# A change to a kernel

A Trainium2 kernel in raw Bass. Each change is traced through the code before it is run; then its result is given, and at the end why.

## The inputs

From the reference program:

~~~python
kernel_name = 'mk_adj_preln_d1_adj_r2_b2a7dd'
_drawn_inputs = setup_inputs
def setup_inputs(seed: int=0):
    np.random.seed(seed)
    _w = jnp.asarray
    def _rec_inputs():
        import jax
        import jax.numpy as jnp
        _gk = jax.random.key(seed)
        x = 7.22e-05 + 1 * jax.random.normal(jax.random.fold_in(_gk, 1), (4096, 512), jnp.float32)
        _a = jax.random.bernoulli(jax.random.fold_in(_gk, 2), 0.00195312, (4096, 4096))
        _a = jnp.logical_or(_a, jnp.swapaxes(_a, -1, -2))
        _a = jnp.logical_or(_a, jnp.eye(4096, dtype=bool))
        _af = _a.astype(jnp.float32)
        adj = _af
        return (x, adj)
    x, adj = _rec_inputs()
    def _L0_gnn_setup():
        import jax, jax.numpy as jnp
        import numpy as np
        N = 4096
        D = 512
        key = jax.random.key(seed)
        ks = jax.random.split(key, 13)
        w_scale = 1.0 / np.sqrt(D)
        inp = {'query': jax.random.normal(ks[0], (N, D), dtype=jnp.float32), 'key': jax.random.normal(ks[1], (N, D), dtype=jnp.float32), 'value': jax.random.normal(ks[2], (N, D), dtype=jnp.float32), 'adj_matrix': jax.random.randint(ks[3], (N, N), 0, 2).astype(jnp.float32), 'Wq': jax.random.normal(ks[4], (D, D), dtype=jnp.float32) * w_scale, 'bq': jax.random.normal(ks[5], (D,), dtype=jnp.float32) * 0.01, 'Wk': jax.random.normal(ks[6], (D, D), dtype=jnp.float32) * w_scale, 'bk': jax.random.normal(ks[7], (D,), dtype=jnp.float32) * 0.01, 'Wv': jax.random.normal(ks[8], (D, D), dtype=jnp.float32) * w_scale, 'bv': jax.random.normal(ks[9], (D,), dtype=jnp.float32) * 0.01, 'Wm': jax.random.normal(ks[10], (D, D), dtype=jnp.float32) * w_scale, 'bm': jax.random.normal(ks[11], (D,), dtype=jnp.float32) * 0.01}
        return inp
    _L0_gnn_all = _L0_gnn_setup()
    _L0_gnn_in = {k: v for k, v in _L0_gnn_all.items() if k in ('key', 'value', 'Wq', 'bq', 'Wk', 'bk', 'Wv', 'bv', 'Wm', 'bm')}
    del _L0_gnn_all
    return {'x': x, 'adj': adj, 'L0_gnn_key': _L0_gnn_in['key'], 'L0_gnn_value': _L0_gnn_in['value'], 'L0_gnn_Wq': _L0_gnn_in['Wq'], 'L0_gnn_bq': _L0_gnn_in['bq'], 'L0_gnn_Wk': _L0_gnn_in['Wk'], 'L0_gnn_bk': _L0_gnn_in['bk'], 'L0_gnn_Wv': _L0_gnn_in['Wv'], 'L0_gnn_bv': _L0_gnn_in['bv'], 'L0_gnn_Wm': _L0_gnn_in['Wm'], 'L0_gnn_bm': _L0_gnn_in['bm']}
def setup_inputs(seed=0):
    import zlib
    import numpy as np
    out = dict(_drawn_inputs(seed))
    spreads = {}
    factors = {'L0_gnn_bq': 64.0, 'L0_gnn_bk': 64.0, 'L0_gnn_bv': 6.089, 'L0_gnn_bm': 5.69}
    for name, (base, spread) in spreads.items():
        noise = np.random.default_rng([zlib.crc32(name.encode()), seed]).standard_normal(out[name].shape)
        drawn = base * np.exp(spread * noise) if base else spread * noise
        out[name] = jnp.asarray(drawn.astype(out[name].dtype))
    for name, factor in factors.items():
        out[name] = (out[name] * factor).astype(out[name].dtype)
    return out
~~~

## The kernel

This version passes the check below. Parts that the changes do not touch are left out, as marked.

~~~python
import concourse.bass as bass
from concourse import mybir
from contextlib import ExitStack
def adjacency_attention(nc, x, adj, key, value, Wq, bq, Wk, bk, Wv, bv, Wm, bm, out):
    fp32 = mybir.dt.float32
    fp16 = mybir.dt.float16
    bf16 = mybir.dt.bfloat16
    i32 = mybir.dt.int32
    ALU = mybir.AluOpType
    ACT = mybir.ActivationFunctionType
    X = mybir.AxisListType.X
    ABSMAX = bass.bass_isa.ReduceOp.absmax
# ... lines 13 to 16 left out
    CW = 512
    CM = CW // P
    NC = M // CW
    NB = N // P
    STEPS = NB * NC
    PASS = 2 * NC
    NPASS = STEPS // PASS
    LAG_P = 9
    LAG_V = 11
    NPAIR = NC // 2
# ... lines 27 to 31 left out
    PSCALE = 16384.0
# ... lines 33 to 35 left out
    with ctx:
        def sb(name, shape, dt=fp32):
# ... lines 38 to 50 left out
        qT = sb("qT", [P, 2, 2, ND, P], fp16)
        pT = sb("pT", [P, 2, 2, CM, P], fp16)
        ph = sb("ph", [P, 2, CW], fp16)
        row = sb("row", [P, 2, D], fp16)
        drop = sb("drop", [P, CW])
# ... lines 56 to 59 left out
        early = sb("early", [P, CW // 2])
# ... lines 61 to 78 left out
        OWN = 3
        unit = sb("unit", [P, OWN, NPAIR])
# ... lines 81 to 88 left out
        S = [bank("S0"), bank("S1")]
# ... lines 90 to 110 left out
        ROUND = {0: [W[0], O[0], O[1], S[0]], 1: [W[0], O[0], O[1], S[0]], 2: [W[0], O[0], O[1], S[1]]}
        B_BANKS = [M1, W[0], O[1], M0]
        def bank_of(n):
            if FILLS[n] == "B":
                return B_BANKS[n - FILLS.index("B")]
# ... lines 116 to 138 left out
        def k_pair(g, half, s, n=1):
            at = (g * 2 + half) * ND * CW + s * CW
            return Kbuf[:, :].bitcast(fp16)[:, at:at + n * CW]
# ... lines 142 to 151 left out
            at = (2 * j + half) * D
            return Vbuf[:, :].bitcast(fp16)[:, at:at + D]
        FIRST_ORDER, SECOND_ORDER = [0, 1, 5, 7, 4, 3, 6, 2], [4, 2, 5, 3, 6, 0, 7, 1]
        FIRST_PROBS, SECOND_PROBS = [2, 3, 4, 5, 6, 7, 0, 1], [6, 7, 2, 3, 0, 1, 4, 5]
# ... lines 156 to 167 stand in the diff
            return (FIRST_ORDER if j % PASS < NC else SECOND_ORDER)[j % NC]
        def probs_group_at(i, j):
            if isinstance(i, int) and i + j // PASS <= 0:
                return j % NC
            return (FIRST_PROBS if j % PASS < NC else SECOND_PROBS)[j % NC]
        def tile_of(i, j):
            return z_slot(j // NC % 2, group_at(i, j))
        def probs_of(i, u):
            return z_slot(u // NC % 2, probs_group_at(i, u))
        def ring(q, h, s):
            at = UNIT * 2 * ND * CW + (q * 4 + h * 2 + s) * CW
            return Kbuf[:, :].bitcast(fp16)[:, at:at + CW]
        def ring_slot(q):
            at = UNIT * 2 * ND * CW + q * 4 * CW
            return Kbuf[:, :].bitcast(fp16)[:, at:at + 4 * CW]
        def z_slot(p, g):
            return Zbuf[:, p, g * CW:(g + 1) * CW]
# ... lines 185 to 187 left out
        mixes = Zbuf[:, 0, 2 * CW:4 * CW]
        qS = ring_slot(MIX_Q).rearrange("p (h s n) -> p h s n", h=2, s=2 * ND)
        XF = M0
        LATE = [W[0], S[0], S[1]]
        CHAIN = {"T1": 3, "T2": 2, "T4": 2, "T3": 3}
        PIECES = [(w, t, s) for w in range(NU) for s in range(2) for t in CHAIN]
        HEAD = {1: (1, 2, 3, 4, 4, 5), 2: (8, 9, 10, 11, 11, 12), 3: (14, 15, 16, 17, 17, 18),
                4: (21, 22, 23, 24, 24, 25), 5: (29, 30, 31, 32, 32, 33), 6: (37, 38, 39, 40, None, 41)}
        def chain_before(m):
            return sum(CHAIN[t] for _, t, _ in PIECES[:m])
# ... lines 198 to 256 left out
        scores_done = sem("scores_done")
        z1_ready = sem("z1_ready")
        abs_ready = sem("abs_ready")
        drop_ready = sem("drop_ready")
# ... lines 261 to 264 left out
        pT_in = [sem(f"pT_in{s}") for s in range(2)]
        pT_spare = [sem(f"pT_spare{s}") for s in range(2)]
        last_row, last_T, last_hi, last_lo = sem("last_row"), sem("last_T"), sem("last_hi"), sem("last_lo")
        p_hi = sem("p_hi")
        p_lo = sem("p_lo")
        pv_done = sem("pv_done")
        split_seen, slot_seen = sem("split_seen"), sem("slot_seen")
# ... lines 272 to 275 left out
        kb_stored, kt_stored = sem("kb_stored"), sem("kt_stored")
        kept_in, kr_in = sem("kept_in"), {q: sem(f"kr_in{q}") for q in RING_Q}
        x_step, kt_hi, kt_lo = sem("x_step"), sem("kt_hi"), sem("kt_lo")
        s_steps, s_made, s_hi, s_ready = sem("s_steps"), sem("s_made"), sem("s_hi"), sem("s_ready")
        p1_mm, unit_mm, p1_ready, mixed, y_ready = sem("p1_mm"), sem("unit_mm"), sem("p1_ready"), sem("mixed"), sem("y_ready")
# ... lines 281 to 285 left out
        def wait(eng, s, v):
            if not (isinstance(v, int) and v <= 0):
                eng.wait_ge(s, v)
        class Step:
            def __init__(self, i, j):
                self.t, self.j, self.c, self.p = PASS * i + j, j, j % NC, (j // NC) % 2
                self.b = 2 * i + j // NC
                fixed = isinstance(i, int)
                t, b = (self.t, self.b) if fixed else (PASS + j, 2 + j // NC)
                late = fixed and i > 0
                self.has_scores = not late or t < STEPS
                self.has_max = t >= 1 and (not late or t - 1 < STEPS)
                self.has_P = t >= LAG_P and (not late or t - LAG_P < STEPS)
                self.has_V = t >= LAG_V and (not late or t - LAG_V < STEPS)
                self.i = i
                def row_at(stage, steady):
                    if fixed and self.t < 42:
                        found = [n + 1 for n in HEAD if HEAD[n][stage] == self.t]
# ... lines 304 to 313 stand in the diff
                self.halves_q = row_at(5, j in (0, NC + 1))
                self.has_next = not late or b + 1 < NB
                self.has_exp = b >= 1 and (not late or b - 1 < NB)
                self.has_out = b >= 2 and (not late or b - 2 < NB)
                self.more_adj = not late or t + ADJ_SLOTS < STEPS
                self.more_x = self.halves_q is not None and (not late or self.halves_q < NB)
                self.pair = NPAIR * 2 * i + (j - LAG_P) // 2
                self.p_turn = PASS // 2 * i + (j - LAG_P + 1) // 2
                self.p_before = PASS // 2 * i + (j - LAG_P) // 2
                self.v_turn = PASS // 2 * i + (j - LAG_V) // 2
                self.g = group_at(i, j)
                self.in_slot = NC * (j // NC) + (self.g if fixed and i == 1 else (FIRST_PROBS, SECOND_PROBS)[j // NC].index(self.g))
                self.strassen = self.has_scores and (not fixed or i >= TWO_FROM)
                self.three = self.strassen and NU > 2 and (not fixed or i >= THREE_FROM)
                order = list(range(NU if self.three else 2)) if self.strassen else []
                firsts = {g: (w, n) for w in order for n, g in enumerate(UNITS[w])}
# ... lines 330 to 335 stand in the diff
                if self.unit is not None:
                    self.count = self.before + order.index(self.w)
                    lates = [n for n in range(NC, j) if group_at(i, n) in seconds]
                    self.y_before = 3 * self.before + (order.index(self.w) if j < NC else len(order) + len(lates))
                self.prefetch = self.strassen and (not fixed or i < NPASS - 1)
                self.making = self.t - MAKE_STEP if fixed and MAKE_STEP - 1 <= self.t < MAKE_STEP + 2 * len(PIECES) else None
                self.adj_n = (PASS // ADJ_SLOTS) * i + j // ADJ_SLOTS
        def factor_at(s, what):
            if s.three:
                found = {**KEPT_TWO, **KEPT_THREE}.get((s.w, what))
                turns, passes, loads = TURNS_THREE, s.i - THREE_FROM, {q: (THREE_FROM - TWO_FROM) * len(TURNS_TWO[q]) for q in RING_Q}
            else:
                found = KEPT_TWO.get((s.w, what))
                turns, passes, loads = TURNS_TWO, s.nth, {q: 0 for q in RING_Q}
            if found is not None:
                return found, None
            q = next(q for q in RING_Q if (s.w, what) in turns[q])
            return q, 16 * (loads[q] + len(turns[q]) * passes + turns[q].index((s.w, what)) + 1)
# ... lines 354 to 360 left out
        def second(s):
            u = s.j - LAG_P
            return u % 2 == 1 and not (isinstance(s.t, int) and s.t - LAG_P < SECOND_ROW)
        def spare(u):
            return isinstance(u, int) and u >= STEPS - NC and u // 2 % 2 == 0
        def spares(u):
            return sum(spare(k) for k in range(u % 2, u, 2)) if isinstance(u, int) else 0
        def slot_of(u, turn):
            if spare(u):
                return adjb[:, turn, :].bitcast(fp16).rearrange("p (h m n) -> p h m n", h=2, m=CM)
            return pT[:, turn, :, :, :]
        def landed(eng, u, turn, before):
            if spare(u):
                wait(eng, pT_spare[turn], 16 * (spares(u) + before))
            else:
                wait(eng, pT_in[turn], 16 * (u // 2 - spares(u) + before))
        def own(t, b):
            return isinstance(t, int) and b < OWN
        def unit_of(t, b, p, k):
            return unit[:, b, k:k + 1] if own(t, b) else common[:, 3, k:k + 1]
# ... lines 381 to 385 left out
        def rows_p(s):
            if spare(s.t - LAG_P):
                return qT[:, (s.j - LAG_P) % 2, :, :, :].rearrange("p h s n -> p h (s n)")
            return osb[:, :].bitcast(fp16).rearrange("p (h n) -> p h n", h=2) if second(s) else ph[:, :, :]
        def run(engine, step):
            for i in range(FIRST):
                for j in range(PASS):
                    step(Step(i, j))
            with engine.Fori(FIRST, NPASS - 1) as i:
                for j in range(PASS):
                    step(Step(i, j))
            for j in range(PASS):
# ... lines 398 to 402 left out
        def _(sp):
            def load_adj(b, c, slot):
                sp.dma_start(adjb[:, slot, :], adj[bass.ds(b * P, P), c * CW:(c + 1) * CW])\
# ... lines 406 to 418 left out
            def load_factor(what, q):
                sp.dma_start(ring_slot(q), kt[FACTORS.index(what), :, :]).then_inc(kr_in[q] if q in kr_in else kept_in, 16)
            def h_T(s):
                wait(sp, h_split, s.turned - 1)
                sp.sem_inc(split_seen, 1)
                wait(sp, outp_done, s.turned - 4)
                sp.sem_inc(slot_seen, 1)
# ... lines 426 to 431 left out
            sp.dma_start(Wm_sb, Wm.rearrange("(k p) d -> p k d", p=P)).then_inc(m_in, 16)
            sp.dma_start(Wv_sb, Wv.rearrange("(p k) d -> p k d", k=ND)).then_inc(wv_in, 16)
            load_values([0, 1])
# ... lines 435 to 476 stand in the diff
                        dst = kt[FACTORS.index((w, t)), :, :].rearrange("p (h s n) -> p h s n", h=2, s=2)
                        sp.wait_ge(kt_lo, s.making + 1)
                        sp.dma_start(dst[:, :, part, half * 256:(half + 1) * 256], tb[:, :, :]).then_inc(kt_stored, 16)
                if s.c == 4 and s.has_out and not last_out(s):
                    wait(sp, o_split, s.b - 1)
                    sp.sem_inc(split_seen, 1)
                    if s.has_next:
                        wait(sp, qp_done, s.b + 2)
                        sp.sem_inc(slot_seen, 1)
                    sp.dma_start_transpose(ho[:, :, :, :].rearrange("p h s n -> p (h s) n"), rows).then_inc(o_in, 16)
                if s.halves_q is not None:
                    wait(sp, q_split, s.halves_q - 1)
                    sp.sem_inc(split_seen, 1)
                    wait(sp, scores_done, NC * (s.halves_q - 2))
                    sp.sem_inc(slot_seen, 1)
                    sp.dma_start_transpose(qT[:, 1 - s.p, :, :, :].rearrange("p h s n -> p (h s) n"), rows).then_inc(q_in, 16)
# ... lines 493 to 503 left out
                if s.making is not None:
                    if s.making in range(1, 2 * 3 * NU, 2):
                        w, k = divmod(s.making // 2, 3)
                        factor, g, at = (("B11", UNITS[w][0], 0), ("B21", UNITS[w][0], 2), ("B22", UNITS[w][1], 2))[k]
                        raw = Kbuf[:, :].bitcast(fp16)[:, g * 2 * ND * CW:(g + 1) * 2 * ND * CW]\
                            .rearrange("p (h n) -> p h n", h=2)[:, :, at * CW:(at + 2) * CW]
                        sp.dma_start(kt[FACTORS.index((w, factor)), :, :].rearrange("p (h n) -> p h n", h=2), raw).then_inc(kb_stored, 16)
                if isinstance(s.t, int) and s.t in (43, 44, 45, 48):
                    k = (43, 44, 45, 48).index(s.t)
                    if k == 0:
                        sp.wait_ge(kb_stored, 16 * 3 * NU)
                        sp.wait_ge(x_step, chain_before(8))
                        sp.wait_ge(scores_done, 43)
                    sp.wait_ge(kt_stored, 16 * (28 if k == 3 else 16))
                    load_factor(list(KEPT_TWO)[k], k)
                if isinstance(s.t, int) and s.t in (49, 50):
# ... lines 520 to 526 stand in the diff
                    sp.wait_ge(kb_stored, 16 * 3 * NU)
                    sp.wait_ge(scores_done, s.t)
                    what = list(KEPT_THREE)[s.j - 10]
                    load_factor(what, KEPT_THREE[what])
# ... lines 531 to 542 left out
        def _(pool):
# ... lines 544 to 548 left out
            def identity(nth):
                pool.memset(ident[:, :], 0.0).then_inc(ident_ready, 1)
                pool.wait_ge(ident_ready, 2 * nth - 1)
# ... lines 552 to 588 left out
            def first_row_units(k):
# ... lines 590 to 592 left out
                nc.gpsimd.tensor_scalar(unit[:, 0, k:k + 1], kst[:, 5, k:k + 1], qfirst[:, 2:3], None, ALU.mult)
# ... lines 594 to 627 left out
            def row_mixes(i):
                nth = i - TWO_FROM
                for p, full in enumerate(FULLS):
                    hi, lo = [qT[:, p, h, :, :].rearrange("p s n -> p (s n)") for h in range(2)]
                    wait(pool, q_in, 16 * (2 * i + p))
                    wait(pool, p_lo, PASS * (i - 1) + NC - 2)
# ... lines 634 to 636 left out
                wait(pool, p_lo, PASS * (i - 1) + NC)
                wait(pool, s_steps, 3 * nth + 2)
                nc.gpsimd.tensor_tensor(s1, a21, a22, ALU.add).then_inc(s_steps, 1)
                wait(pool, s_steps, 3 * nth + 3)
                nc.gpsimd.tensor_tensor(s2, s1, a11, ALU.subtract).then_inc(s_made, 1)
                wait(pool, s_made, 2 * nth + 1)
                nc.gpsimd.tensor_tensor(s4, a12, s2, ALU.subtract)
                nc.gpsimd.tensor_tensor(s3, a11, a21, ALU.subtract).then_inc(s_made, 1)
            def step(s):
# ... lines 646 to 682 left out
                if isinstance(s.t, int) and s.t == STEPS - PASS:
                    pool.wait_ge(kt_stored, 16 * 2 * len(PIECES))
# ... lines 685 to 692 left out
        def _(pe):
# ... lines 694 to 734 left out
            def bank_of_next():
                before = last_in_bank(fill)
                if before is not None:
                    by_act = read_by_act(before)
                    pe.wait_ge(start_act if by_act else start_dve, reads(before, by_act))
# ... lines 740 to 792 left out
            def unread(n):
                for _ in range(n):
                    nc.tensor.matmul(S[1][:, 0:P], ident[:, :], ident[:, :], start=True, stop=True)
# ... lines 796 to 814 left out
            sum_over_partitions(S[1][:, :], sum_q).then_inc(aside_mm, 1)
# ... lines 816 to 835 left out
            def landed_factor(s, what):
                q, loads = factor_at(s, what)
                if loads is not None:
                    wait(pe, kr_in[q], loads)
                return q
            def unit_product(ps, lhs, q, start):
                for f in range(2):
                    last = split_product(ps[:, :], [lhs[:, h, f, :] for h in range(2)], [ring(q, h, f) for h in range(2)],
                                         start and f == 0, f == 1, added=not start)
                return last
            def step(s):
                if s.has_scores:
# ... lines 848 to 853 left out
                    if s.unit is None:
                        wait(pe, z1_ready, s.t - 1)
                        for f in range(ND):
                            last = split_product(S[s.j % 2][:, :], [qT[:, s.p, h, f, :] for h in range(2)],
                                                 [k_pair(s.g, h, f) for h in range(2)], f == 0, f == ND - 1)
                        last.then_inc(scores_done, 1)
# ... lines 860 to 866 stand in the diff
                        unit_product(W[0], qS[:, :, 2:4, :], factor_at(s, "T2")[0], True).then_inc(unit_mm, 1)
                        unit_product(S[s.j % 2], qS[:, :, 0:2, :], landed_factor(s, "T1"), True).then_inc(unit_mm, 1)
                    elif s.unit == 2:
                        wait(pe, z1_ready, s.t - 1)
                        unit_product(LATE[s.w], qS[:, :, 4:6, :], landed_factor(s, "T3"), True).then_inc(scores_done, 1)
                    else:
                        wait(pe, z1_ready, s.t - 1)
                        unit_product(LATE[s.w], qT[:, 1, :, 2:4, :], landed_factor(s, "T4"), False).then_inc(scores_done, 1)
# ... lines 875 to 898 left out
                if s.has_V:
                    jw = s.j - LAG_V
                    if isinstance(s.t, int) and s.t - LAG_V >= STEPS - NC:
                        landed(pe, s.t - LAG_V, jw % 2, 1)
                    else:
                        wait(pe, pT_in[jw % 2], 16 * (s.v_turn + 1))
                    if jw % NC == 0:
                        wait(pe, o_split, s.b - 2)
                        if isinstance(s.t, int) and s.t < LAG_V + PASS:
# ... lines 908 to 913 left out
                    for m in range(CM):
                        if s.unit == 0 and m == CM - 1:
                            wait(pe, p1_ready, s.count + 1)
                            unit_product(S[s.j % 2], qT[:, 0, :, 2:4, :], landed_factor(s, "B21"), False).then_inc(scores_done, 1)
                        if s.unit == 1 and m == CM - 1:
                            wait(pe, mixed, 2 * s.count + 2)
                            wait(pe, s_ready, 2 * s.nth + 2)
                            unit_product(S[s.j % 2], qS[:, :, 6:8, :], landed_factor(s, "B22"), False).then_inc(scores_done, 1)
                        tile = probs_group_at(s.i, jw) * CM + m
                        last = split_product(O[(jw // NC) % 2][:, :], [slot_of(s.t - LAG_V, jw % 2)[:, h, m, :] for h in range(2)],
                                             [v_pair(tile, h) for h in range(2)],
                                             jw % NC == 0 and m == 0, jw % NC == NC - 1 and m == CM - 1)
                    last.then_inc(pv_done, 1)
                if s.projected is not None:
                    if isinstance(s.t, int) and s.t < NC:
                        pe.wait_ge(k_small, 4 * NPAIR)
                    elif isinstance(s.t, int) and s.t < PASS:
                        pe.wait_ge(start_dve, reads(FILLS.index("B"), False))
                    project_q(s.projected, s.projected - 4)
                if s.c == 3 and s.has_out and last_out(s):
                    pe.wait_ge(ident_ready, 4)
                    pe.wait_ge(kt_lo, 2 * len(PIECES))
# ... lines 936 to 960 left out
        def _(act):
            for n, b in enumerate((bq, bk, bv)):
                act.dma_start(bias_rows[n:n + 1, :], b.rearrange("(a d) -> a d", a=1)).then_inc(b_in, 16)
            def h_T(n, out_before):
                wait(act, xT_done, n)
                wait(act, outp_done, out_before)
                nc.scalar.activation(ho[:, 0, :, :].rearrange("p s n -> p (s n)"), M0[:, :], ACT.Copy).then_inc(h_hi, 1)
            def q_high(n, p):
                wait(act, qTp_done, n)
                nc.scalar.activation(qT[:, p, 0, :, :].rearrange("p s n -> p (s n)"), M0[:, :], ACT.Copy).then_inc(q_hi, 1)
            fill = 0
            def high_of(dst, scale):
                nonlocal fill
                act.wait_ge(start_mm, fill + 1)
                nc.scalar.activation(dst, bank_of(fill)[:, :], ACT.Copy, scale=scale).then_inc(start_hi, 1)
                fill += 1
            def high_of_pair(dst, scale):
                nonlocal fill
                nc.scalar.activation(dst, pair_of_banks(fill), ACT.Copy, scale=scale).then_inc(start_hi, 2)
# ... lines 980 to 989 left out
            def square_key(g, nth):
                act.wait_ge(k_in[g], 16)
                if nth > 0:
                    act.wait_ge(k_sum, nth)
# ... lines 994 to 996 left out
            def weights_transposed():
                nonlocal fill
                act.wait_ge(k_sum, NC)
                for k in range(0, ND, 2):
                    act.wait_ge(start_mm, fill + 2)
                    nc.scalar.activation(WmT[:, k:k + 2, :].rearrange("p k d -> p (k d)"), pair_of_banks(fill), ACT.Copy).then_inc(start_act, 2)
# ... lines 1003 to 1012 left out
            def high_b_of(k):
                nonlocal fill
                nc.scalar.activation(B_sb[:, 0, k, :], bank_of(fill)[:, :], ACT.Copy, scale=b_scale).then_inc(start_hi, 1)
# ... lines 1016 to 1024 left out
            nc.scalar.activation(qbias[:, :], S[1][:, :], ACT.Copy).then_inc(aside_read, 1)
            act.wait_ge(aside_mm, 2)
            nc.scalar.activation(qk, once, ACT.Copy).then_inc(aside_read, 1)
# ... lines 1028 to 1049 left out
            def value_high(j):
# ... lines 1051 to 1054 left out
                if by_pool(j):
                    act.wait_ge(v_scaled, sum(by_pool(k) for k in range(j + 1)))
                    nc.scalar.activation(v_pair(j, 0), v_stage(j), ACT.Copy).then_inc(v_hi, 1)
                else:
                    nc.scalar.activation(v_pair(j, 0), v_stage(j), ACT.Copy, scale=v_scale).then_inc(v_hi, 1)
            def step(s):
                if s.unit == 0:
                    wait(act, p1_mm, s.count + 1)
                    wait(act, p_lo, PASS * (s.i - 1) + NC + SECOND_PROBS.index(U_SLOTS[s.w]) + 1)
                    nc.scalar.activation(SUM_U[s.w], S[s.j % 2][:, :], ACT.Copy).then_inc(p1_ready, 1)
                if s.has_P:
                    u = s.j - LAG_P
                    if u % 2 == 0:
                        wait(act, exp_done, s.pair + 1)
                    if isinstance(s.t, int) and s.t - LAG_P < SECOND_ROW:
                        wait(act, pT_in[1 - u % 2], 16 * s.p_turn)
                    elif isinstance(s.t, int) and s.t - LAG_P >= STEPS - NC:
                        landed(act, s.t - LAG_P, u % 2, 0)
                    else:
                        wait(act, pT_in[u % 2], 16 * s.p_before)
                    if isinstance(s.t, int) and s.t - LAG_P == SECOND_ROW:
                        in_pairs(act, M // P - 1)
                    nc.scalar.activation(rows_p(s)[:, 0, :], probs_of(s.i, u), ACT.Copy, scale=PSCALE).then_inc(p_hi, 1)
                if s.making is not None and s.making >= 0:
                    half = s.making % 2
                    act.wait_ge(x_step, chain_before(s.making // 2 + 1))
                    wait(act, kt_stored, 16 * s.making)
                    nc.scalar.activation(tb[:, 0, :], XF[:, half * 256:(half + 1) * 256], ACT.Copy).then_inc(kt_hi, 1)
                if isinstance(s.t, int):
# ... lines 1084 to 1086 left out
                        key_high(s.t + FIRST_KEYS)
                    if s.t == B_OUT[0]:
                        high_b(True)
                    if s.t == B_OUT[1]:
# ... lines 1091 to 1096 stand in the diff
                    nc.scalar.activation(drop[:, :], tile_of(s.i, s.j), ACT.Abs).then_inc(abs_ready, 1)
                if s.c % 2 == 0 and s.has_exp:
                    k, pp = probs_group_at(s.i, s.j - NC) // 2, 1 - s.p
                    if s.c == 0:
                        wait(act, smax_ready, s.b)
# ... lines 1102 to 1114 stand in the diff
                    wait(act, xn_ready, s.halves_h)
                    wait(act, rstd_ready, s.halves_h)
                    wait(act, q_in, 16 * (s.halves_h - 2))
                    wait(act, o_in, 16 * (s.halves_h - 4))
                    nc.scalar.activation(row[:, 0, :], xq[:, :], ACT.Copy, scale=rstd[:, 2:3]).then_inc(h_hi, 1)
                if s.c == 3 and s.has_out and last_out(s):
                    act.wait_ge(outp_done, NB - 1)
                    for h in range(2):
                        act.wait_ge(last_T, h + 1)
                        nc.scalar.activation(ho[:, 0, 2 * h:2 * h + 2, :].rearrange("p s n -> p (s n)"), (M0, W[0])[h][:, 0:256],
                                             ACT.Copy).then_inc(last_hi, 1)
                if s.c == 3 and s.has_out and not last_out(s):
                    wait(act, rsum_ready, 3 * (s.b - 1))
                    wait(act, pv_done, NC * (s.b - 1))
                    wait(act, q_in, 16 * (s.b + 1) if s.has_next else 16 * (NB - 1))
                    nc.scalar.activation(row[:, 0, :], O[s.p][:, :], ACT.Copy, scale=rsum[:, 2:3]).then_inc(o_hi, 1)
                if s.halves_q is not None:
# ... lines 1132 to 1136 left out
                    nc.scalar.activation(row[:, 0, :], xq[:, :], ACT.Copy).then_inc(q_hi, 1)
# ... lines 1138 to 1147 left out
        def _(dve):
# ... lines 1149 to 1153 left out
            def normalise(n):
                wait(dve, stats_ready, n)
                nc.vector.tensor_scalar(xq[:, :], xq[:, :], mv[:, 0:1], 0.0, ALU.subtract, ALU.max).then_inc(xn_ready, 1)
# ... lines 1157 to 1188 left out
            def row_units(n, p, a, b, before):
# ... lines 1190 to 1195 left out
                nc.vector.tensor_scalar(unit[:, n - 1, a:b], kst[:, 5, a:b], qst[:, 2:3], None, ALU.mult)
                nc.vector.tensor_scalar(rs[:, p, 0, a:b], kst[:, 3, a:b], qst[:, 3:4], None, ALU.mult).then_inc(units_ready, 1)
                wait(dve, units_ready, before + 1)
# ... lines 1199 to 1202 left out
            def h_low(n):
                wait(dve, h_hi, n)
                nc.vector.scalar_tensor_tensor(out=ho[:, 1, :, :].rearrange("p s n -> p (s n)"), in0=M0[:, :], scalar=1.0,
                                               in1=ho[:, 0, :, :].rearrange("p s n -> p (s n)"),
                                               op0=ALU.mult, op1=ALU.subtract).then_inc(hT_ready, 1)
            def q_low(n, p):
                wait(dve, q_hi, n)
                nc.vector.tensor_tensor(qT[:, p, 1, :, :].rearrange("p s n -> p (s n)"), M0[:, :],
                                        qT[:, p, 0, :, :].rearrange("p s n -> p (s n)"), ALU.subtract).then_inc(q_ready, 1)
# ... lines 1212 to 1262 left out
            def low_of(high, low, scale):
                nonlocal fill
                dve.wait_ge(start_hi, sum(f != "Wm^T" for f in FILLS[:fill + 1]))
                nc.vector.scalar_tensor_tensor(out=low, in0=bank_of(fill)[:, :], scalar=scale, in1=high,
                                               op0=ALU.mult, op1=ALU.subtract).then_inc(start_dve, 1)
                fill += 1
            def low_of_pair(high, low, scale):
                nonlocal fill
                dve.wait_ge(start_hi, sum(f != "Wm^T" for f in FILLS[:fill + 2]))
                nc.vector.scalar_tensor_tensor(out=low, in0=pair_of_banks(fill), scalar=scale, in1=high,
                                               op0=ALU.mult, op1=ALU.subtract).then_inc(start_dve, 2)
# ... lines 1274 to 1284 left out
            nc.vector.tensor_copy(early[:, P:P + 3 * ND].rearrange("p (b k) -> p k b", b=3),
# ... lines 1286 to 1344 left out
            def value_low(j):
                if not by_pool(j):
                    dve.wait_ge(v_hi, j + 1)
                    nc.vector.scalar_tensor_tensor(out=v_pair(j, 1), in0=v_stage(j), scalar=v_scale,
                                                   in1=v_pair(j, 0), op0=ALU.mult, op1=ALU.subtract).then_inc(v_ready, 1)
            def make_factor(m):
                w, t, f = PIECES[m]
                b11, b12, b21, b22 = [[k_pair(g, h, f + at) for h in range(2)] for at in (0, 2) for g in UNITS[w]]
                terms = {"T1": [(b12[0], b11[0], ALU.subtract), (None, b12[1], ALU.add), (None, b11[1], ALU.subtract)],
                         "T2": [(b22[0], None, ALU.subtract), (None, b22[1], ALU.add)],
                         "T4": [(b21[0], None, ALU.subtract), (None, b21[1], ALU.add)],
                         "T3": [(b22[0], b12[0], ALU.subtract), (None, b22[1], ALU.add), (None, b12[1], ALU.subtract)]}
                wait(dve, kt_lo, 2 * m)
                for k, (first, second, op) in enumerate(terms[t]):
                    wait(dve, x_step, chain_before(m) + k)
                    nc.vector.tensor_tensor(XF[:, :], XF[:, :] if first is None else first,
                                            XF[:, :] if second is None else second, op).then_inc(x_step, 1)
            def low_of_mixes(s, k):
# ... lines 1363 to 1368 stand in the diff
                        wait(dve, drop_ready, s.t)
                    q, c = (s.j - 1) // NC % 2, group_at(s.i, s.j - 1)
                    last = tile_of(s.i, s.j - 1)
# ... lines 1372 to 1374 left out
                    if s.c == 0:
                        wait(dve, cmax_ready, s.t)
                        if own(s.t, s.b - 1):
# ... lines 1378 to 1381 left out
                            nc.vector.tensor_tensor(smx[:, q, 0:NPAIR], smx[:, q, 0:NPAIR], unit[:, s.b - 1, :], ALU.mult).then_inc(rowmax_ready, 1)
# ... lines 1383 to 1388 left out
                            nc.vector.tensor_tensor(smx[:, q, 0:NC], cmx[:, q, :], minus8[:, :], ALU.mult).then_inc(rowmax_ready, 1)
                            wait(dve, rowmax_ready, s.b + 2 * OWN)
                            nc.vector.tensor_reduce(smx[:, q, NC + 1:NC + 2], smx[:, q, 0:NC], X, ALU.min).then_inc(smax_ready, 1)
# ... lines 1392 to 1397 stand in the diff
                    nc.vector.tensor_tensor(SUM_U[s.w], W[0][:, :], SUM_U[s.w], ALU.add).then_inc(mixed, 1)
                    wait(dve, unit_mm, 2 * s.count + 2)
                    wait(dve, drop_ready, s.t)
# ... lines 1401 to 1406 stand in the diff
                        dve.wait_ge(first_units, 2 * (s.c // 2 + 1))
                    elif s.c == 0:
                        wait(dve, units_ready, s.b + 1 if not (isinstance(s.b, int) and s.b == 0) else 0)
                    if isinstance(s.t, int) and NC <= s.t < NC + ND:
# ... lines 1411 to 1414 left out
                    wait(dve, scores_done, s.t + 1)
                    wait(dve, adj_in[s.j % ADJ_SLOTS], 16 * (s.adj_n + 1))
                    wait(dve, p_lo, s.t - PASS - s.j + s.in_slot + 1)
                    wait(dve, drop_ready, s.t)
                    shift = rs[:, r, 3, s.g // 2:s.g // 2 + 1]
                    if not s.unit:
                        nc.vector.scalar_tensor_tensor(out=z, in0=S[s.j % 2][:, :], scalar=shift,
                                                       in1=adjb[:, s.j % ADJ_SLOTS, :], op0=ALU.add, op1=ALU.mult)\
                            .then_inc(z1_ready, 1)
                    else:
                        late = LATE[s.w]
                        bank, other = ((S[s.j % 2], SUM_U[s.w]), (late, SUM_W[s.w]), (late, SUM_U[s.w]))[s.unit - 1]
                        wait(dve, mixed, 2 * s.count + 2)
                        nc.vector.scalar_tensor_tensor(out=z, in0=bank[:, :], scalar=shift, in1=other,
# ... lines 1429 to 1435 stand in the diff
                        widest("K2", 1).then_inc(wide_done, 1)
                    if s.t == 1:
                        key_scales("K2")
                    if s.t == 3:
                        key_scales("K3")
                    if s.t == VB_LARGEST:
                        dve.wait_ge(v_sum, len(V_PARTS))
# ... lines 1443 to 1453 stand in the diff
                    nc.vector.tensor_tensor(tb[:, 1, :], XF[:, half * 256:(half + 1) * 256], tb[:, 0, :], ALU.subtract).then_inc(kt_lo, 1)
                if isinstance(s.t, int) and s.t < NC - FIRST_KEYS:
                    key_low(s.t + FIRST_KEYS)
# ... lines 1457 to 1469 left out
                    value_low(j)
                if s.has_scores:
                    wait(dve, abs_ready, s.t + 1)
                    if s.stats is not None:
# ... lines 1474 to 1481 stand in the diff
                if isinstance(s.t, int) and s.t == B_OUT[1]:
                    low_of_pair(*[B_sb[:, h, 2:4, :].rearrange("p k d -> p (k d)") for h in range(2)], b_scale)
                for j in v_tiles(s, 1):
# ... lines 1485 to 1499 left out
                if s.stats is not None:
                    mean_var()
                if s.halves_h is not None:
                    normalise(s.halves_h)
                if s.making is not None and s.making % 2 == 1 and s.making < 2 * len(PIECES) - 2:
                    make_factor((s.making + 1) // 2)
                if s.c == 3 and s.has_out:
# ... lines 1507 to 1510 left out
                    nc.vector.tensor_scalar(rsum[:, 1:2], rsum[:, 0:1], PSCALE, None, ALU.mult).then_inc(rsum_ready, 1)
                    wait(dve, rsum_ready, 3 * o + 2)
                    nc.vector.reciprocal(rsum[:, 2:3], rsum[:, 1:2]).then_inc(rsum_ready, 1)
                    if last_out(s):
                        dve.wait_ge(rsum_ready, 3 * NB)
                        dve.wait_ge(pv_done, STEPS)
# ... lines 1517 to 1519 left out
                        for h in range(2):
                            dve.wait_ge(last_hi, h + 1)
                            nc.vector.tensor_tensor(ho[:, 1, 2 * h:2 * h + 2, :].rearrange("p s n -> p (s n)"), (M0, W[0])[h][:, 0:256],
                                                    ho[:, 0, 2 * h:2 * h + 2, :].rearrange("p s n -> p (s n)"), ALU.subtract)\
                                .then_inc(last_lo, 1)
                    else:
                        wait(dve, o_hi, o + 1)
                        nc.vector.scalar_tensor_tensor(out=row[:, 1, :], in0=O[q][:, :], scalar=rsum[:, 2:3], in1=row[:, 0, :],
                                                       op0=ALU.mult, op1=ALU.subtract).then_inc(o_split, 1)
                if s.halves_h is not None:
                    wait(dve, h_hi, s.halves_h)
                    wait(dve, rstd_ready, s.halves_h)
                    nc.vector.scalar_tensor_tensor(out=row[:, 1, :], in0=xq[:, :], scalar=rstd[:, 2:3], in1=row[:, 0, :],
                                                   op0=ALU.mult, op1=ALU.subtract).then_inc(h_split, 1)
# ... lines 1534 to 1541 left out
                if s.halves_q is not None:
                    wait(dve, q_hi, s.halves_q)
                    nc.vector.tensor_tensor(row[:, 1, :], xq[:, :], row[:, 0, :], ALU.subtract).then_inc(q_split, 1)
# ... lines 1545 to 1573 left out
    for i, (shape, dtype) in enumerate(_OUTS):
# ... lines 1575 to 1579 left out
~~~

## The check

Each version is built for the chip and then run in the instruction-level simulator with its race detector on. The run must end, and the outputs must be finite and agree with the reference within bounds. A version can fail by a data race, a semaphore race, a deadlock, NaN or inf, wrong values, a read of memory that it has not written, or a refusal by the build. The simulator fills memory that was never written with NaN and refuses most reads of bytes that still belong to an earlier tile.

## Change 1, to the kernel above

~~~diff
--- before.py
+++ after.py
@@ -156,12 +156,12 @@
         UNIT, NU, MAKE_STEP, FIRST = 4, len(UNITS), 19, 4
         TWO_FROM, THREE_FROM = 3, 5
         RING_Q, MIX_Q = (4, 5, 6), 7
-        KEPT_TWO = {(0, "B11"): 0, (0, "T2"): 1, (1, "B11"): 2, (1, "T2"): 3}
-        KEPT_THREE = {(2, "B11"): -4, (2, "T2"): -3, (2, "B21"): -2, (1, "B22"): -1}
-        TURNS_TWO = {4: [(0, "B21"), (0, "B22"), (1, "B22"), (0, "T4"), (1, "T4")], 5: [(1, "B21"), (1, "T1"), (0, "T3")],
-                     6: [(0, "T1"), (1, "T3")]}
-        TURNS_THREE = {4: [(0, "B21"), (0, "B22"), (2, "B22"), (0, "T4"), (1, "T4")], 5: [(1, "B21"), (1, "T1"), (0, "T3"), (2, "T4")],
-                       6: [(0, "T1"), (2, "T1"), (2, "T3"), (1, "T3")]}
+        KEPT_TWO = {(0, "T2"): 0, (0, "T3"): 1, (0, "T4"): 2, (1, "T2"): 3}
+        KEPT_THREE = {(2, "T2"): -4, (2, "T3"): -3, (2, "T4"): -2, (1, "T3"): -1}
+        TURNS_TWO = {4: [(0, "B11"), (1, "B21"), (1, "T1"), (1, "T4")], 5: [(0, "B21"), (0, "T1"), (1, "B22")],
+                     6: [(1, "B11"), (0, "B22"), (1, "T3")]}
+        TURNS_THREE = {4: [(0, "B11"), (1, "B21"), (2, "B11"), (1, "B22"), (1, "T4")],
+                       5: [(0, "B21"), (0, "T1"), (2, "B21"), (2, "T1")], 6: [(1, "B11"), (0, "B22"), (1, "T1"), (2, "B22")]}
         def group_at(i, j):
             if isinstance(i, int) and i + j // PASS <= 0:
                 return j % NC
@@ -304,10 +304,10 @@
                         return found[0] if found else None
                     if not steady:
                         return None
-                    n = self.b + (3 if self.c >= 5 else 2)
+                    n = self.b + (3 if self.c >= 5 or stage == 0 else 2)
                     return n if not late or n <= NB else None
-                self.stats = row_at(0, self.c == 5)
-                self.halves_h = row_at(1, self.c == 6)
+                self.stats = row_at(0, j in (NC // 2, NC + 5))
+                self.halves_h = row_at(1, j in (NC // 2 + 1, NC + 6))
                 self.turned = row_at(2, self.c == 7)
                 self.projected = row_at(3, self.c == 7)
                 self.scaled = row_at(4, j in (0, NC + 4))
@@ -330,6 +330,7 @@
                 seconds = {g: (w, 3 - n) for w in order for n, g in enumerate(UNITS[w])}
                 self.w, self.unit = (firsts if j < NC else seconds).get(group_at(i, j), (0, None))
                 self.nth = i - TWO_FROM
+                self.early = self.strassen and 2 <= j < NC
                 self.before = 0
                 if self.strassen:
                     self.before = len(order) * (i - THREE_FROM) + 2 * (THREE_FROM - TWO_FROM)
@@ -435,42 +436,50 @@
             sp.wait_ge(dot_done, 1)
             sp.dma_start(xq[:, :], x[P:2 * P, :]).then_inc(x_in, 16)
             sp.dma_start(obias[:, :], bm.partition_broadcast(P)).then_inc(bm_in, 16)
-            FACTOR_STEPS = {3: ((0, "B22"), 4), 4: ((1, "T1"), 5), 5: ((2, "B22"), 4), 8: ((0, "T4"), 4), 9: ((2, "T4"), 5),
-                            10: ((1, "T3"), 6), 11: ((1, "T4"), 4), 12: ((1, "B21"), 5), 13: ((0, "T1"), 6), 15: ((0, "B21"), 4)}
+            AHEAD = {12: ((1, "T4"), 4), 13: ((0, "B21"), 5), 14: ((1, "B11"), 6), 15: ((0, "B11"), 4)}
+            STARTS_TWO = {3: ((0, "T1"), 5), 4: ((1, "T1"), 4), 5: ((1, "T3"), 6), **AHEAD}
+            STARTS_THREE = {3: ((0, "T1"), 5), 4: ((2, "B11"), 4), 5: ((1, "T1"), 6), 6: ((2, "T1"), 5), **AHEAD}
+            INNER_TWO = {2: ((1, "B21"), 4), 3: ((0, "B22"), 6), 4: ((1, "B22"), 5)}
+            INNER_THREE = {2: ((1, "B21"), 4), 3: ((0, "B22"), 6), 4: ((2, "B21"), 5), 5: ((1, "B22"), 4), 6: ((2, "B22"), 6)}
+            def load_probs(s):
+                u = s.j - LAG_P
+                wait(sp, p_lo, s.t - LAG_P + 1)
+                sp.sem_inc(split_seen, 1)
+                turn = s.t - LAG_P
+                if not isinstance(s.t, int) or turn < STEPS - NC:
+                    wait(sp, pv_done, s.t - LAG_P - 1)
+                elif turn >= STEPS - NC + 2:
+                    wait(sp, pv_done, turn - 3)
+                sp.sem_inc(slot_seen, 1)
+                sp.dma_start_transpose(slot_of(turn, u % 2).rearrange("p h m n -> p (h m) n"),
+                                       rows_p(s).rearrange("p h n -> p (h n)"))\
+                    .then_inc(pT_spare[u % 2] if spare(turn) else pT_in[u % 2], 16)
             def step(s):
                 rows = row[:, :, :].rearrange("p h d -> p (h d)")
                 if s.turned is not None and not (isinstance(s.t, int) and s.t < PASS):
                     h_T(s)
-                if s.strassen and s.j in FACTOR_STEPS:
-                    what, q = FACTOR_STEPS[s.j]
-                    what = (1, "B22") if what == (2, "B22") and not s.three else what
-                    if (s.three or what[0] < 2) and (s.prefetch or s.j < 12):
-                        sp.wait_ge(kt_stored, 16 * (2 * len(PIECES) if s.three else 32))
-                        wait(sp, scores_done, s.t)
-                        load_factor(what, q)
+                starts = STARTS_THREE if s.three else STARTS_TWO
+                if s.strassen and s.j in starts and (s.prefetch or s.j < 13):
+                    sp.wait_ge(kt_stored, 16 * (2 * len(PIECES) if s.three else 32))
+                    wait(sp, scores_done, s.t)
+                    load_factor(*starts[s.j])
+                if s.early:
+                    load_probs(s)
+                    inner = INNER_THREE if s.three else INNER_TWO
+                    if s.j in inner:
+                        if s.j == 4 or s.j == 6:
+                            wait(sp, unit_mm, 2 * s.before + s.j - 2)
+                        else:
+                            wait(sp, p1_mm, s.before + {2: 1, 3: 2, 5: 3}[s.j])
+                        load_factor(*inner[s.j])
                 if s.has_scores and s.more_adj:
                     wait(sp, z1_ready, s.t + 1)
                     sp.sem_inc(slot_seen, 1)
                     load_adj(s.b + (s.c + ADJ_SLOTS) // NC, group_at(s.i, s.j + ADJ_SLOTS), s.j % ADJ_SLOTS)
                 if s.turned is not None and isinstance(s.t, int) and s.t < PASS:
                     h_T(s)
-                if s.has_P:
-                    u = s.j - LAG_P
-                    wait(sp, p_lo, s.t - LAG_P + 1)
-                    sp.sem_inc(split_seen, 1)
-                    turn = s.t - LAG_P
-                    if not isinstance(s.t, int) or turn < STEPS - NC:
-                        wait(sp, pv_done, s.t - LAG_P - 1)
-                    elif turn >= STEPS - NC + 2:
-                        wait(sp, pv_done, turn - 3)
-                    sp.sem_inc(slot_seen, 1)
-                    sp.dma_start_transpose(slot_of(turn, u % 2).rearrange("p h m n -> p (h m) n"),
-                                           rows_p(s).rearrange("p h n -> p (h n)"))\
-                        .then_inc(pT_spare[u % 2] if spare(turn) else pT_in[u % 2], 16)
-                if s.three and s.j in (4, 7) or s.strassen and s.j == 6:
-                    w = (4, 6, 7).index(s.j)
-                    wait(sp, unit_mm, 2 * s.before + 2 * w + 2)
-                    load_factor(((2, "T1"), (0, "T3"), (2, "T3"))[w], (6, 5, 6)[w])
+                if s.has_P and not s.early:
+                    load_probs(s)
                 if s.making is not None:
                     if s.making >= 0:
                         (w, t, part), half = PIECES[s.making // 2], s.making % 2
@@ -520,7 +529,7 @@
                     if s.t == 49:
                         sp.wait_ge(x_step, chain_before(16))
                         sp.wait_ge(scores_done, 47)
-                    for what, q in ([((0, "B21"), 4), ((0, "T1"), 6)], [((1, "B21"), 5)])[s.t - 49]:
+                    for what, q in ([((0, "B11"), 4), ((0, "B21"), 5)], [((1, "B11"), 6)])[s.t - 49]:
                         load_factor(what, q)
                 if isinstance(s.t, int) and s.i == THREE_FROM - 1 and 10 <= s.j < 14:
                     sp.wait_ge(kt_stored, 16 * 2 * len(PIECES))
@@ -860,7 +869,7 @@
                     elif s.unit == 0:
                         wait(pe, z1_ready, s.t - 1)
                         pe.wait_ge(kept_in, 16 * (8 if s.three else 4))
-                        unit_product(S[s.j % 2], qT[:, 0, :, 0:2, :], factor_at(s, "B11")[0], True).then_inc(p1_mm, 1)
+                        unit_product(S[s.j % 2], qT[:, 0, :, 0:2, :], landed_factor(s, "B11"), True).then_inc(p1_mm, 1)
                     elif s.unit == 1:
                         wait(pe, z1_ready, s.t - 1)
                         wait(pe, s_ready, 2 * s.nth + 1)
@@ -1091,6 +1100,13 @@
                         high_b(False)
                 for j in v_tiles(s, 0):
                     value_high(j)
+                if s.strassen and s.j == 2:
+                    act.wait_ge(x_step, chain_before(16))
+                    wait(act, scores_done, PASS * s.i)
+                    for k in range(2):
+                        wait(act, s_made, 2 * s.nth + k + 1)
+                        nc.scalar.activation(qS[:, 0, 4 * k:4 * k + 4, :].rearrange("p s n -> p (s n)"), mixes[:, k * CW:(k + 1) * CW], ACT.Copy)\
+                            .then_inc(s_hi, 1)
                 if s.has_scores:
                     wait(act, z1_ready, s.t + 1)
                     wait(act, cmax_ready, s.t)
@@ -1102,13 +1118,6 @@
                     at = Zbuf[:, pp, 2 * k * CW:2 * (k + 1) * CW]
                     nc.scalar.activation(at, at, ACT.Exp, bias=smx[:, pp, NC + 1:NC + 2], scale=unit_of(s.t, s.b - 1, pp, k),
                                          accum_out=psums[:, pp, k:k + 1]).then_inc(exp_done, 1)
-                if s.strassen and s.j == 2:
-                    act.wait_ge(x_step, chain_before(16))
-                    wait(act, scores_done, PASS * s.i)
-                    for k in range(2):
-                        wait(act, s_made, 2 * s.nth + k + 1)
-                        nc.scalar.activation(qS[:, 0, 4 * k:4 * k + 4, :].rearrange("p s n -> p (s n)"), mixes[:, k * CW:(k + 1) * CW], ACT.Copy)\
-                            .then_inc(s_hi, 1)
                 for j in v_tiles(s, 1):
                     value_high(j)
                 if s.halves_h is not None:
@@ -1363,6 +1372,13 @@
                 wait(dve, s_hi, 2 * s.nth + k + 1)
                 high, low = [qS[:, h, 4 * k:4 * k + 4, :].rearrange("p s n -> p (s n)") for h in range(2)]
                 nc.vector.tensor_tensor(low, mixes[:, k * CW:(k + 1) * CW], high, ALU.subtract).then_inc(s_ready, 1)
+            def probs_low(s):
+                u = s.j - LAG_P
+                if s.early:
+                    wait(dve, drop_ready, s.t)
+                wait(dve, p_hi, s.t - LAG_P + 1)
+                nc.vector.scalar_tensor_tensor(out=rows_p(s)[:, 1, :], in0=probs_of(s.i, u), scalar=PSCALE,
+                                               in1=rows_p(s)[:, 0, :], op0=ALU.mult, op1=ALU.subtract).then_inc(p_lo, 1)
             def tile_max(s):
                 if s.has_max:
                     if not s.has_scores:
@@ -1392,6 +1408,9 @@
             def step(s):
                 r = s.p
                 z = tile_of(s.i, s.j)
+                if s.strassen and s.j == 3:
+                    for k in range(2):
+                        low_of_mixes(s, k)
                 if s.unit == 1:
                     wait(dve, p1_ready, s.count + 1)
                     wait(dve, unit_mm, 2 * s.count + 1)
@@ -1401,6 +1420,8 @@
                     wait(dve, p_lo, PASS * (s.i - 1) + NC + SECOND_PROBS.index(W_SLOTS[s.w]) + 1)
                     wait(dve, mixed, 2 * s.count + 1)
                     nc.vector.tensor_tensor(SUM_W[s.w], S[s.j % 2][:, :], SUM_U[s.w], ALU.add).then_inc(mixed, 1)
+                if s.early:
+                    probs_low(s)
                     tile_max(s)
                 if s.has_scores:
                     if isinstance(s.t, int) and s.t < NC:
@@ -1429,7 +1450,7 @@
                                                        op0=ALU.add, op1=ALU.add).then_inc(y_ready, 1)
                         wait(dve, y_ready, s.y_before + 1)
                         nc.vector.tensor_tensor(z, z, adjb[:, s.j % ADJ_SLOTS, :], ALU.mult).then_inc(z1_ready, 1)
-                if s.unit != 1:
+                if not s.early:
                     tile_max(s)
                 if isinstance(s.t, int):
                     if s.t == 0:
@@ -1443,11 +1464,8 @@
                         nc.vector.tensor_reduce(wmax[:, 4:5], vsum[:, :], X, ALU.max).then_inc(part_max, 1)
                 if s.stats is not None:
                     row_stats(s.stats)
-                if s.has_P:
-                    u = s.j - LAG_P
-                    wait(dve, p_hi, s.t - LAG_P + 1)
-                    nc.vector.scalar_tensor_tensor(out=rows_p(s)[:, 1, :], in0=probs_of(s.i, u), scalar=PSCALE,
-                                                   in1=rows_p(s)[:, 0, :], op0=ALU.mult, op1=ALU.subtract).then_inc(p_lo, 1)
+                if s.has_P and not s.early:
+                    probs_low(s)
                 if s.making is not None and s.making >= 0:
                     dve.wait_ge(kt_hi, s.making + 1)
                     half = s.making % 2
@@ -1474,8 +1492,6 @@
                         wait(dve, bn_ready, s.stats)
                     nc.vector.tensor_scalar(drop[:, :], drop[:, :], *limits_of(s), ALU.is_lt, ALU.mult)\
                         .then_inc(drop_ready, 1)
-                if s.strassen and s.j in (2, 3):
-                    low_of_mixes(s, s.j - 2)
                 if isinstance(s.t, int) and s.t == B_OUT[0]:
                     for k in range(2):
                         low_of(B_sb[:, 0, k, :], B_sb[:, 1, k, :], b_scale)
~~~

### Trace

1. The hunks, in order.
- Factor tables: `KEPT_TWO`, `KEPT_THREE`, `TURNS_TWO` and `TURNS_THREE` now keep T factors resident and ring the B factors (Kbuf ring slots 4, 5, 6).
- `row_at`: steady `stats` moves to j 4 and 13, `halves_h` to 5 and 14 (xq, row).
- `Step`: new flag `early`, strassen steps j 2..7.
- sync: new load schedule, waits on `p1_mm` and `unit_mm`, and `load_probs` placed before `load_adj` in early steps.
- First ring loads at t 49, 50.
- PE: B11 goes through `landed_factor`.
- act: the copies of `mixes` into qS go ahead of the abs at j 2.
- vector: `probs_low` and `tile_max` go ahead of the scores in early steps; both `low_of_mixes` run at the start of j 3.

2. How many units are live? `FIRST` is 4 and making needs a fixed t, so pieces must end before t 64. Two units give 32 halves, t 19..50; three would run to t 66. The start loads wait for 32 stores, which agrees with two. The two-unit path is therefore the one to trace. The omitted `UNITS` is read from `p1_mm` offsets {2:1, 3:2} and `unit_mm`: unit 0 at j 2 and 3, unit 1 at j 4 and 6. `SECOND_ORDER` then gives T3 at j 8 and 12, T4 at j 10 and 14.

3. Ring 4, pass 3 onward. (0,B11) is loaded at t 49, later at j 15. (1,B21) follows at j 2 after `p1_mm` before+1, when the B11 product has finished. (1,T1) follows at j 4 after `scores_done` t, which includes the j 3 B21 product. (1,T4) follows at j 12, after j 6 used T1. This is the order in `TURNS_TWO[4]`; `kr_in` values for nth 0 are 16, 32, 48, 64. The last pass drops j 13..15 by `s.j < 13` but keeps j 12, which j 14 needs. It agrees.

4. Rings 5 and 6. Ring 5: (0,B21) used j 2; (0,T1) loaded j 3 after j 2 is scored, used j 4; (1,B22) loaded j 4 after `unit_mm` 2*before+2, used j 6; (0,B21) reloaded j 13. Ring 6: (1,B11) at t 50, used j 3; (0,B22) at j 3 after `p1_mm` before+2, used j 4; (1,T3) at j 5 after j 4 is scored, used j 12; reload j 14. Each overwrite waits on the last reader, and each reader waits on `kr_in` through `landed_factor`, the newly changed B11 included.

5. Who wrote the factors before they are fetched? Slots 0..2 take (0,T2), (0,T3), (0,T4) behind 16 stores, which is exactly the eight pieces of w 0. Slot 3 takes (1,T2), whose second part is piece 13; it ends with store 28, the constant waited for. B factors are raw copies, behind `kb_stored`, waited at t 43. T starts wait for 32 stores; store 32 belongs to t 50 and SP issues it before step 51. PE waits `kept_in` 64, the four kept loads. Slots 0..3 overlay groups 4 and 5, last scored at t 40 and 42, and `scores_done` 43 covers both. Groups 6 and 7 were scored at t 44 and 46, under the wait for 47.

6. Can the inner waits stop SP for ever? At j 2 SP waits for PE's B11 product, which needs `z1_ready` t-1 and factors loaded earlier. At j 4 it waits for T2 and T1, which need (0,T1) from SP's j 3 and `s_ready` 2*nth+1 from the start of vector j 3. No printed line makes those need SP work placed after the wait. `load_probs` at step j needs `p_lo` t-8, now issued by vector before z; act's `p_hi` for it precedes act's wait for z. That circle does not exist in the printed lines.

7. The moved mixes. Act at j 2 now waits `s_made` before abs, and vector's j 2 drop needs that abs. The mixes need `p_lo` PASS*(i-1)+NC, reached with the vector step j 0, and `q_in` of the row handled by `halves_q` at j 0. Neither needs abs of j 2. The pool step that calls `row_mixes` is left out, so its place among other pool work is not shown. qS overwrite is held by `scores_done` PASS*i. Vector waits `s_hi` for both k at j 3, before DVE writes z of groups 3 and 2 (j 5, 7) over the `mixes` bytes.

8. `tile_max` moved ahead of z. Does it read `drop` without a wait? Inside, the printed `drop_ready` wait sits behind `not s.has_scores`. `probs_low` runs just before it and waits `drop_ready` s.t when early. The Trainium skill, under VectorE, warns that the drain does not make a same-engine read-after-write safe; this semaphore does that. Act's abs still waits `cmax_ready` s.t before overwriting `drop`. The suspicion fails here.

9. `probs_low` early: j 2..7 reads u -7..-2, slots of parity 1, while z writes parity 0. `p_hi` supplies the high half. SUM_W's own `p_lo` wait precedes `probs_low` in the step, as formerly, so it needs only earlier steps. Spares start at turn 248; early turns of the last pass end at 238, so the two address schemes do not meet.

10. Rows. At j 4, `row_at` stage 0 yields b+3; at j 5, c is 5, so also b+3, and likewise at 13 and 14. HEAD ends with row 7 at t 37; steady goes 8 at t 45, 9 at t 52: no gap. Row reuse: `halves_h` at j 5 waits `o_in` 16*(b-1), the o transpose issued at j 4, whose waits (`o_split` from j 3, `qp_done` b+2 from the previous j 15) are already behind. The h transpose at j 7 comes before the next row write at j 9. The x load and pool's rstd lines are left out; printed uses go by row number.

11. Weighing. Ring counts, kept slots, row numbering and the reordered vector work agree in every trip traced. The riskiest new access is the overwrite of ring 4 by (1,B21) inside step 2; `wait(sp, p1_mm, ...)`, together with B11's new `landed_factor` wait, closes it. The residual doubt is a hidden pool line making act's earlier `s_made` wait circular. The forecast is that it passes.

Verdict before the run: it passes the check (chance of passing: 80 in 100).

### Result

The version passed the check. It also gave the right result on a Trainium2 chip.

## Why change 1 passed

A near version failed with a data race:

~~~text
RaceCondition: Single-core race (core 0)
READ(drop) without proper synchronization with prior op WRITE(drop) which is DVE instruction #570, but this READ is only synchronized with DVE instructions through #567.
Prior Instruction I-7525 : DVE TensorScalarPtr wait:S[abs_ready]>=50 out=[dt.float32@drop_set:[[512, 128], [1, 512]]] in=[dt.float32@drop_set:[[512, 128], [1, 512]], dt.float32@common_set+4:[[16, 128], [1, 1]], dt.float32@common_set+8:[[16, 128], [1, 1]]] op0=AluOpType.is_lt reverse0=False op1=AluOpType.mult reverse1=False apply_transpose=False is_tensor_scalar_addr=False is_scalar_tensor_tensor=False is_tensor_tensor_scan=False negate_second_output=False  update:S[drop_ready]++1
[cut]
~~~

From that version to this one:

~~~diff
--- before.py
+++ after.py
@@ -1375,4 +1375,6 @@
             def probs_low(s):
                 u = s.j - LAG_P
+                if s.early:
+                    wait(dve, drop_ready, s.t)
                 wait(dve, p_hi, s.t - LAG_P + 1)
                 nc.vector.scalar_tensor_tensor(out=rows_p(s)[:, 1, :], in0=probs_of(s.i, u), scalar=PSCALE,
@@ -1420,6 +1422,6 @@
                     nc.vector.tensor_tensor(SUM_W[s.w], S[s.j % 2][:, :], SUM_U[s.w], ALU.add).then_inc(mixed, 1)
                 if s.early:
+                    probs_low(s)
                     tile_max(s)
-                    probs_low(s)
                 if s.has_scores:
                     if isinstance(s.t, int) and s.t < NC:
~~~

The reordering is most easily broken at `drop`. `tile_max` now runs before z in early steps. Its printed `wait(dve, drop_ready, s.t)` stands under `if not s.has_scores:`, and early steps have scores. The score block's own `wait(dve, drop_ready, s.t)` now comes after it.

This version calls `probs_low(s)` first, and under `if s.early:` that waits `drop_ready` for s.t. The drop of step t-1 brings the semaphore to exactly t, so the write is complete before the reduction.

The near version had neither: `tile_max(s)` came first and `probs_low` had no such wait. Its message names a DVE write of `drop` waiting `abs_ready` >= 50. That is step 49, since the drop waits `s.t + 1`. The read is then likely `tile_max` at step 50, j 2 of pass 3, the first early step; the message does not print the reader. It was ordered only through DVE #567, while the write is #570.

The passing kernel before the change was protected because `tile_max` followed the score block's wait or, for unit 1, the branch's own `drop_ready` wait.

The message shows it for these two DVE instructions, and the Trainium skill's VectorE page has the rule: the automatic DRAIN after every DVE op does not make a same-engine read-after-write safe; a semaphore does.

The trace in hindsight. Step 8 decided it: it asked whether `tile_max` reads `drop` unguarded and closed that with the wait in `probs_low`, the very line the near version lacked. Step 11 ranked the ring 4 overwrite as riskiest, but step 8 had already covered the real risk.

Recounted: store 32 falls at t 50; piece 13 ends with store 28; groups 4 and 5 are last scored at t 40 and 42; rows 8 and 9 take their statistics at t 45 and 52.

Step 7 rested on the left-out pool step, step 9 on the unprinted `W_SLOTS` for the order of `p_lo`, and step 10 on the x load and rstd lines. The simulator pass settles the doubt about a circle through `s_made` there; the separate chip run gave the right result.

To carry over. When a Vector read is moved ahead of a block, list the waits in that block that guarded it, and check that a semaphore wait for the earlier Vector write still precedes the read in every kind of step.
